# A change to a kernel

A Trainium2 kernel in raw Bass. Each change is traced through the code before it is run; then its result is given, and at the end why.

## The inputs

From the reference program:

~~~python
kernel_name = 'mk_adaln_ffn_d2_seqx_r4_3d198b'
~~~

The reference program's inputs, by name, type and shape:

~~~text
x: float32 [32, 64, 1024]
cond_128: float32 [32, 128]
fside_S_0: float32 [64]
L0_cond_W0: float32 [128, 128]
L0_cond_b0: float32 [128]
L0_cond_W1: float32 [128, 128]
L0_cond_b1: float32 [128]
L0_cond_W2: float32 [128, 8]
L0_cond_b2: float32 [8]
L0_cond_weight: float32 [8, 64, 64, 1]
L0_cond_bias_k: float32 [8, 64]
L0_ffn_weight: float32 [1024, 1024]
L0_ffn_bias: float32 [1024]
L0_ffn_gate_w: float32 [8, 1024]
L0_ffn_in_channel_scale: float32 [8, 1024]
L0_ffn_out_channel_scale: float32 [8, 1024]
L1_cond_weight: float32 [64, 16, 9]
L1_cond_c_weight: float32 [64, 128]
L1_ffn_W: float32 [1024, 1024]
L1_ffn_b: float32 [1024]
L1_ffn_Wq: float32 [256, 1024]
L1_ffn_Wk: float32 [256, 1024]
L1_ffn_A: float32 [8, 16, 1024]
L1_ffn_Bm: float32 [8, 1024, 16]
~~~

## The kernel

This version passes the check below. Parts that the changes do not touch are left out, as marked.

~~~python
from contextlib import ExitStack
import concourse.bass as bass
from concourse import mybir
F32 = mybir.dt.float32
F32R = mybir.dt.float32r
ALU = mybir.AluOpType
ACT = mybir.ActivationFunctionType
AX = mybir.AxisListType
P = 128
B, S, H = 32, 64, 1024
TILES = B * S // P
PAIRS = TILES // 2
L8 = H // P
HALF = 512
E = 8
K8 = 8
R = 16
DK = 32
GROUPS, CG, TAPS = 4, 16, 9
NBG = 2 * GROUPS
NB = P + 1
NQK = 2 * E * DK
NA = E * R
NW = NQK + NA + HALF
C_W0, C_W1, C_W2 = 0, 128, 256
# ... lines 26 to 31 stand in the diff
    x1_dram = nc.dram_tensor("x1_scratch", (TILES * P, H), F32, kind="Internal").ap()
    rows_dram = nc.dram_tensor("token_rows_scratch", (2, B, S), F32, kind="Internal").ap()
    aggb_row = rows_dram[0:1].rearrange("a b s -> a (b s)")
    ctx_row = rows_dram[1:2].rearrange("a b s -> a (b s)")
    ctx = ExitStack()
    with ctx:
        def sb(name, shape, dt=F32):
            return ctx.enter_context(nc.sbuf_tensor(name, shape, dt))
        def sem(name):
            return ctx.enter_context(nc.semaphore(name))
        def sems(name):
            return [sem(f"{name}{p}") for p in range(2)]
        cst = sb("cst", [P, C_END])
        rws = sb("rws", [64, R_END])
        late = sb("late", [P, 2 * L8 * HALF], F32R)
        early = sb("early", [P, 2, L8, NW], F32R)
        lora = sb("lora", [P, 2, H], F32R)
        band = sb("band", [P, 2, 2 * GROUPS, P], F32R)
        stage = sb("stage", [P, 2, NW])
        scale_w = sb("scale_w", [64, H], F32R)
        parts = sb("parts", [P, 2, 2, L8, P], F32R)
        work = sb("work", [P, 4, H])
        xs = sb("xs", [P, 2, H])
        shared = sb("shared", [P, 2 * NBG * NB])
        taps = sb("taps", [P, 2, NBG, NB], F32R)
        bias_bc = sb("bias_bc", [P, H])
        row_bc = sb("row_bc", [P, 2, P])
        routing = sb("routing", [P, 4, 4, E], F32R)
        routing_t = sb("routing_t", [64, P], F32R)
        gate = sb("gate", [P, 64])
        qk = sb("qk", [P, 2, NQK // 2])
        wh = sb("wh", [P, NA])
        wh_t = sb("wh_t", [P, 2, P], F32R)
        hid = sb("hid", [P, 2, B])
        att = sb("att", [B, 64])
        att_t = sb("att_t", [K8, B])
        tok_rows = sb("tok_rows", [B, 2, S])
        signs = late[:, :].rearrange("p (c n) -> p c n", c=L8)
        wlate_s = late[:, :].rearrange("p (a c n) -> p a c n", a=2, c=L8)
        y_t = work[:, 0, :].rearrange("p (c t) -> p c t", c=L8)
        os_sb = work[:, 1, :]
        resid = work[:, 2:4, :]
        mix_w = work[0:K8, :, :].rearrange("k a n -> k (a n)").rearrange("k (o i) -> k o i", o=S)
        agg = shared[:, 0:B * S]
        agg_bo = agg.rearrange("p (b o) -> p b o", b=B)
        raw = shared[:, :].rearrange("p (a n r) -> p a n r", a=2, n=NBG)
        ident = cst[:, C_ID:C_ID + P]
        bank = [ctx.enter_context(nc.psum_tensor(f"bank{k}", [P, HALF], F32)) for k in range(8)]
# ... lines 80 to 85 left out
        x_loaded = sems("x_loaded")
        aggb_loaded = sems("aggb_loaded")
        ctx_loaded = sems("ctx_loaded")
        stage_loaded = sems("stage_loaded")
        stage_hi = sems("stage_hi")
        stage_lo = sems("stage_lo")
# ... lines 92 to 101 left out
        agg_zeroed = sem("agg_zeroed")
        agg_done = sem("agg_done")
        agg_ready = sem("agg_ready")
# ... lines 105 to 107 left out
        y_done = sem("y_done")
        y_biased = sem("y_biased")
        logits_done = sem("logits_done")
# ... lines 111 to 118 left out
        routing_copied = sem("routing_copied")
        in_scale_done = sem("in_scale_done")
        out_scale_done = sem("out_scale_done")
        u_ready = sem("u_ready")
        u_hi = sem("u_hi")
        u_lo = sem("u_lo")
        ffn0_done = sem("ffn0_done")
        out_scale_ready = sem("out_scale_ready")
        scaled = sem("scaled")
        xb_ready = sem("xb_ready")
        x1_ready = sem("x1_ready")
        x1_stored = sems("x1_stored")
        pads_zeroed = sem("pads_zeroed")
        raw_loaded = sems("raw_loaded")
        taps_hi = sem("taps_hi")
        taps_lo = sem("taps_lo")
        conv_done = sem("conv_done")
        z_biased = sem("z_biased")
        z_hi = sem("z_hi")
        z_lo = sem("z_lo")
        qk_done = sem("qk_done")
# ... lines 140 to 142 left out
        score_max = sem("score_max")
        score_exp = sem("score_exp")
        score_rcp = sem("score_rcp")
        weights_ready = sem("weights_ready")
        lora_done = sem("lora_done")
        wh_ready = sem("wh_ready")
        wh_turned = sem("wh_turned")
# ... lines 150 to 155 stand in the diff
        out_stored = sems("out_stored")
        block = ctx.enter_context(nc.Block())
        def tile_rows(dram, t):
            return dram[bass.ds(t * P, P), :]
        @block.sync
        def _(sp):
            def load_x(i, p):
                sp.dma_start(xs[:, p, :], tile_rows(x, 2 * i + p)).then_inc(x_loaded[p], 16)
            def load_row(row, i, p, loaded):
                src = row[0:1, bass.ds((2 * i + p) * P, P)]
                sp.dma_start(row_bc[:, p, :], src.broadcast_to([P, P])).then_inc(loaded[p], 16)
            def load_stage(p, src, n):
                sp.dma_start(stage[:, p, 0:n], src).then_inc(stage_loaded[p], 16)
            sp.dma_start(cst[:, :], consts).then_inc(consts_loaded, 16)
# ... lines 170 to 174 left out
            for c in range(2):
                load_stage(c, wsign[:, c, :], H)
            sp.wait_ge(scale_ready, 1)
            sp.dma_start(bias_bc[:, :], bias0.broadcast_to([P, H])).then_inc(bias0_loaded, 16)
# ... lines 179 to 183 left out
            sp.wait_ge(stage_hi[0], 4)
            load_stage(0, wearly[:, 0, :], NW)
            sp.wait_ge(stage_hi[1], 4)
            load_stage(1, toep, H)
            def store_x1(i, p, both):
                sp.wait_ge(x1_ready, both)
                sp.dma_start(tile_rows(x1_dram, 2 * i + p), resid[:, p, :]).then_inc(x1_stored[p], 16)
            def step0(i, p):
                both = 4 * i + 2 * p + 2
                sp.wait_ge(xb_ready, both)
                sp.wait_ge(y_biased, both)
# ... lines 195 to 197 left out
            sp.wait_ge(stage_hi[1], 5)
            sp.wait_ge(stage_lo[1], 1)
            load_stage(1, bm, H)
            with sp.Fori(0, PAIRS - 1) as i:
                step0(i, 0)
                sp.wait_ge(stage_hi[0], i + 5)
                sp.wait_ge(stage_lo[0], i + 1)
                load_stage(0, wearly[:, bass.ds(i + 1, 1), :].rearrange("p a n -> p (a n)"), NW)
                step0(i, 1)
            last = PAIRS - 1
            for p in range(2):
                sp.wait_ge(y_biased, 4 * last + 2 * p + 2)
                load_row(ctx_row, 0, p, ctx_loaded)
            def load_raw(i, p):
                sp.wait_ge(x1_stored[p], 16 * (i + 1))
                src = tile_rows(x1_dram, 2 * i + p).rearrange("(n c) (l q) -> l c n q", c=CG, l=L8)
                half = L8 // 2
                for lo in range(2):
                    for l in range(half):
                        part = (lo * half + l) * CG
                        at = 1 - lo
                        sp.dma_start(raw[part:part + CG, p, :, at:at + P],
                                     src[(1 - lo) * half + l]).then_inc(raw_loaded[p], 16)
            sp.wait_ge(pads_zeroed, 2)
            load_raw(0, 0)
            load_raw(0, 1)
# ... lines 224 to 244 stand in the diff
            with sp.Fori(0, PAIRS - 1) as i:
                for p in range(2):
                    both = 4 * i + 2 * p + 2
                    sp.wait_ge(taps_lo, both)
                    sp.wait_ge(z_biased, both)
                    load_raw(i + 1, p)
                    load_row(ctx_row, i + 1, p, ctx_loaded)
                    store_out(i, p, both)
# ... lines 253 to 261 stand in the diff
            pe.wait_ge(consts_loaded, 16)
            mm(bank[0][:, 0:B], cst[:, C_W0:C_W0 + P], cst[:, C_CT:C_CT + B], start=True, stop=True).then_inc(mlp_done, 1)
            mm(bank[1][0:B, 0:S], cst[:, C_CT:C_CT + B], cst[:, C_CW:C_CW + S], start=True, stop=True).then_inc(ctx_done, 1)
            pe.wait_ge(mlp_act, 1)
            mm(bank[0][:, B:2 * B], cst[:, C_W1:C_W1 + P], hid[:, 0, :], start=True, stop=True).then_inc(mlp_done, 1)
            pe.wait_ge(mlp_act, 2)
            mm(bank[2][0:B, 0:K8], hid[:, 1, :], cst[:, C_W2:C_W2 + K8], start=True, stop=True).then_inc(mlp_done, 1)
            pe.wait_ge(att_step, 5)
            nc.tensor.transpose(bank[3][0:K8, 0:B], att[:, 32:32 + K8], ident[0:B, 0:B]).then_inc(att_turned, 1)
            pe.wait_ge(att_t_ready, 1)
            pe.wait_ge(rows_loaded, 16)
            mm(bank[0][0:B, 0:S], att_t[:, :], rws[0:K8, R_BK:R_BK + S], start=True, stop=True).then_inc(aggb_done, 1)
# ... lines 274 to 282 stand in the diff
                pe.wait_ge(x_loaded[p], 16 * (i + 1))
                for h in range(2):
                    for c in range(4):
# ... lines 286 to 349 stand in the diff
                period0(i, 0, i, 1)
# ... lines 351 to 405 stand in the diff
            pe.wait_ge(stage_lo[1], 2)
            pe.wait_ge(z_biased, 2)
# ... lines 408 to 434 stand in the diff
            for k in range(2):
                act.wait_ge(mlp_done, k + 1)
                do(hid[:, k, :], bank[0][:, k * B:(k + 1) * B], ACT.Gelu,
                   bias=cst[:, C_B0 + k:C_B0 + k + 1]).then_inc(mlp_act, 1)
            act.wait_ge(att_step, 2)
            do(att[:, 16:16 + K8], att[:, 0:K8], ACT.Exp, bias=att[:, 8:9], accum_out=att[:, 9:10]).then_inc(att_exp, 1)
            act.wait_ge(scales_loaded, 16)
            do(scale_w[:, :], bias_bc[0:64, :], ACT.Copy).then_inc(scale_hi, 1)
            def sign_chunk(c):
                p = c % 2
                act.wait_ge(stage_loaded[p], 16 * (c // 2 + 1))
                do(signs[:, c, :], stage[:, p, 0:H], ACT.Sign).then_inc(stage_hi[p], 1)
# ... lines 447 to 460 stand in the diff
                do(gate[:, 8:16], bank[2][:, 0:E], ACT.Exp, bias=gate[:, 0:1], accum_out=gate[:, 1:2]).then_inc(gate_exp, 1)
# ... lines 462 to 469 stand in the diff
            by_token = lambda a, h: a[:, :, 64 * h:64 * h + 64]
            def copy_out_scale(i, p, reused):
                for h in range(2):
                    act.wait_ge(out_scale_done, 4 * i + 2 * p + h + 1)
                    if reused:
                        act.wait_ge(x1_ready, 4 * i + 2 * p - 1 + h)
                    do(os_sb[:, h * HALF:(h + 1) * HALF], bank[6 + h][:, :], ACT.Copy).then_inc(out_scale_ready, 1)
            def round_stage(p, n, loaded, dst):
                act.wait_ge(stage_loaded[p], loaded)
                do(dst, stage[:, p, 0:n], ACT.Copy).then_inc(stage_hi[p], 1)
            def tile0(i, p, reused=True, fresh=False):
                gate_exps(i, p)
                copy_routing(i, p)
                if not fresh:
                    act.wait_ge(ffn0_done, 4 * i + 2 * p - 2)
                round_parts(i, p, u_ready, u_hi, by_block)
                copy_out_scale(i, p, reused)
            tile0(0, 0, False, True)
            round_stage(1, H, 16 * 5, band[:, 0, :, :].rearrange("p a n -> p (a n)"))
            tile0(0, 1, True, True)
            with act.Fori(0, PAIRS - 1) as i:
                round_stage(0, NW, (i + 5) * 16, early[:, 0, bass.ds(i, 1), :].rearrange("p a n -> p (a n)"))
                tile0(i + 1, 0)
                tile0(i + 1, 1)
            def round_taps(i, p, first=False):
                act.wait_ge(raw_loaded[p], (i + 1) * (16 * L8))
                if not first:
                    act.wait_ge(conv_done, 4 * i + 2 * p)
                do(taps[:, 0, :, :], raw[:, p, :, :], ACT.Copy).then_inc(taps_hi, 1)
            round_taps(0, 0, True)
            round_stage(0, NW, 16 * 12, early[:, 0, L8 - 1, :])
            round_stage(1, H, 16 * 6, lora[:, 0, :])
# ... lines 502 to 512 stand in the diff
                act.wait_ge(score_max, 4 * i + 2 * p + 2)
# ... lines 514 to 522 stand in the diff
                period1(i, 0, i, 1, i + 1)
                period1(i, 1, i + 1, 0, i + 1)
            last = PAIRS - 1
            period1(last, 0, last, 1, None)
            period1(last, 1, None, None, None)
        @block.vector
        def _(dve):
# ... lines 530 to 532 left out
            v.tensor_tensor(tok_rows[:, 1, :], bank[1][0:B, 0:S], rws[0:B, R_FS:R_FS + S], ALU.add).then_inc(tok_rows_ready, 1)
            dve.wait_ge(mlp_done, 3)
            v.tensor_tensor(att[:, 0:K8], bank[2][0:B, 0:K8], rws[0:B, R_B2:R_B2 + K8], ALU.add).then_inc(att_step, 1)
# ... lines 536 to 542 left out
            v.tensor_copy(att_t[:, :], bank[3][0:K8, 0:B]).then_inc(att_t_ready, 1)
            dve.wait_ge(aggb_done, 1)
            v.tensor_copy(tok_rows[:, 0, :], bank[0][0:B, 0:S]).then_inc(tok_rows_ready, 1)
            dve.wait_ge(scale_hi, 1)
            v.tensor_scalar(scale_w[:, :], scale_w[:, :].bitcast(F32), rws[:, R_SG:R_SG + 1], None,
                            ALU.mult).then_inc(scale_signed, 1)
            dve.wait_ge(scale_signed, 1)
            v.scalar_tensor_tensor(scale_w[:, :], bias_bc[0:64, :], rws[:, R_LO:R_LO + 1], scale_w[:, :].bitcast(F32),
                                   ALU.mult, ALU.add).then_inc(scale_ready, 1)
            v.memset(routing[:, 2:4, :, :].bitcast(F32), 0.0).then_inc(routing_zeroed, 1)
            dve.wait_ge(agg_zeroed, 1)
            for k in range(4):
# ... lines 555 to 566 stand in the diff
                t1 = 2 * i + p + 1
                dve.wait_ge(logits_done, t1)
                v.tensor_reduce(gate[:, 0:1], bank[2][:, 0:E], AX.X, ALU.max, negate=True).then_inc(gate_max, 1)
                dve.wait_ge(gate_exp, t1)
                v.reciprocal(gate[:, 4:5], gate[:, 1:2]).then_inc(gate_rcp, 1)
                dve.wait_ge(gate_rcp, t1)
                dve.wait_ge(routing_ready, t1 - 1)
                v.tensor_scalar(gate[:, 32:40], gate[:, 8:16], gate[:, 4:5], None, ALU.mult).then_inc(gate_prob, 1)
                dve.wait_ge(gate_prob, t1)
                prob = gate[:, 32:40].rearrange("p (a b e) -> p a b e", a=1, b=1).broadcast_to([P, 2, 2, E])
                v.tensor_copy(routing[:, 0:2, 0:2, :], prob).then_inc(routing_hi, 1)
                dve.wait_ge(routing_hi, t1)
                v.tensor_tensor(routing[:, 0:2, 2:4, :], prob, routing[:, 0:2, 0:2, :].bitcast(F32),
                                ALU.subtract).then_inc(routing_ready, 1)
            def scale_in(i, p):
                for h in range(2):
                    dve.wait_ge(in_scale_done, 4 * i + 2 * p + h + 1)
# ... lines 584 to 591 stand in the diff
            def scale_out(i, p, h):
                dve.wait_ge(ffn0_done, 4 * i + 2 * p + h + 1)
                dve.wait_ge(out_scale_ready, 4 * i + 2 * p + h + 1)
                o = os_sb[:, h * HALF:(h + 1) * HALF]
                v.tensor_tensor(o, bank[4 + h][:, :], o, ALU.mult).then_inc(scaled, 1)
            by_block = lambda a, h: a[:, 4 * h:4 * h + 4, :]
            by_token = lambda a, h: a[:, :, 64 * h:64 * h + 64]
            def period0(i, p, ni, q, last_y=False):
                add_mix_bias(ni, q)
# ... lines 601 to 603 left out
                route(ni, q)
                scale_out(i, p, 0)
                scale_in(ni, q)
                take_rest(ni, q, u_hi, u_lo, by_block)
                scale_out(i, p, 1)
            add_mix_bias(0, 0, True)
            route(0, 0)
            scale_in(0, 0)
            take_rest(0, 0, u_hi, u_lo, by_block)
            with dve.Fori(0, PAIRS - 1) as i:
                period0(i, 0, i, 1)
                period0(i, 1, i + 1, 0)
# ... lines 616 to 625 stand in the diff
                    v.tensor_tensor(zt, bank[h][:, :].rearrange("p (n l c) -> p n l c", n=4, l=L8),
                                    add.broadcast_to([P, 4, L8, CG]), ALU.add).then_inc(z_biased, 1)
            dve.wait_ge(u_lo, 2 * TILES)
# ... lines 629 to 634 stand in the diff
                v.tensor_tensor(qk[:, 1, :], bank[2][:, 0:NQK // 2], qk[:, 0, :], ALU.mult).then_inc(qk_mult, 1)
                dve.wait_ge(qk_mult, t1)
                v.tensor_reduce(gate[:, 24:32], qk[:, 1, :].rearrange("p (e d) -> p e d", e=E), AX.X,
                                ALU.add).then_inc(scores_ready, 1)
                dve.wait_ge(scores_ready, t1)
                v.tensor_reduce(gate[:, 5:6], gate[:, 24:32], AX.X, ALU.max, negate=True).then_inc(score_max, 1)
                dve.wait_ge(score_max, 2 * t1 - 1)
                v.tensor_scalar(gate[:, 2:3], gate[:, 5:6], float(DK) ** -0.5, None, ALU.mult).then_inc(score_max, 1)
                dve.wait_ge(score_exp, t1)
                v.reciprocal(gate[:, 6:7], gate[:, 3:4]).then_inc(score_rcp, 1)
                dve.wait_ge(score_rcp, t1)
                dve.wait_ge(lora_done, t1)
                w = gate[:, 16:24].rearrange("p (e a) -> p e a", a=1).broadcast_to([P, E, R])
                v.scalar_tensor_tensor(wh[:, :].rearrange("p (e r) -> p e r", e=E), w, gate[:, 6:7],
# ... lines 649 to 659 stand in the diff
                    o = resid[:, p, h * HALF:(h + 1) * HALF]
                    v.tensor_tensor(o, bank[4 + 2 * p + h][:, :], o, ALU.add).then_inc(out_ready, 1)
            with dve.Fori(0, PAIRS - 1) as i:
                period1(i, 0, i, 1)
                period1(i, 1, i + 1, 0)
            period1(last, 0, last, 1)
            period1(last, 1, None, None)
        @block.gpsimd
        def _(pool):
            g = nc.gpsimd
            g.memset(agg, 0.0).then_inc(agg_zeroed, 1)
            def add_bias0(i, p, first_tiles=False):
# ... lines 672 to 674 left out
                g.tensor_tensor(resid[:, p, :], xs[:, p, :], bias_bc[:, :], ALU.add).then_inc(xb_ready, 2)
            def make_x1(i, p):
                pool.wait_ge(xb_ready, 4 * i + 2 * p + 2)
                for h in range(2):
                    pool.wait_ge(scaled, 4 * i + 2 * p + h + 1)
                    cols = slice(h * HALF, (h + 1) * HALF)
                    g.tensor_tensor(resid[:, p, cols], os_sb[:, cols], resid[:, p, cols], ALU.add).then_inc(x1_ready, 1)
            def rest_of_stage(p, n, rounded, dst, hi):
                pool.wait_ge(stage_hi[p], rounded)
                g.tensor_tensor(dst, stage[:, p, 0:n], hi.bitcast(F32), ALU.subtract).then_inc(stage_lo[p], 1)
            pool.wait_ge(agg_done, 4)
# ... lines 686 to 688 left out
            rest_of_stage(1, H, 5, band[:, 1, :, :].rearrange("p a n -> p (a n)"),
                          band[:, 0, :, :].rearrange("p a n -> p (a n)"))
            with pool.Fori(0, PAIRS - 1) as i:
                make_x1(i, 0)
                chunk = [early[:, a, bass.ds(i, 1), :].rearrange("p a n -> p (a n)") for a in range(2)]
                rest_of_stage(0, NW, i + 5, chunk[1], chunk[0])
# ... lines 695 to 697 left out
            last = PAIRS - 1
            def rest_of_taps(i, p):
                pool.wait_ge(taps_hi, 2 * i + p + 1)
                g.tensor_tensor(taps[:, 1, :, :], raw[:, p, :, :], taps[:, 0, :, :].bitcast(F32),
                                ALU.subtract).then_inc(taps_lo, 2)
            make_x1(last, 0)
            rest_of_taps(0, 0)
            rest_of_stage(0, NW, 12, early[:, 1, L8 - 1, :], early[:, 0, L8 - 1, :])
# ... lines 706 to 714 stand in the diff
                g.tensor_tensor(resid[:, p, :], resid[:, p, :], bias_bc[:, :], ALU.add).then_inc(resid_ready, 1)
            with pool.Fori(0, PAIRS - 1) as i:
                for p in range(2):
                    add_bias1(i, p)
                    rest_of_taps(i + 1, p)
            add_bias1(last, 0)
            add_bias1(last, 1)
_INS = ["x", "consts", "rows", "mix", "wsign", "scales", "bias0", "toep", "wearly", "wlate", "bm", "bias1"]
def lay_out(a):
# ... lines 724 to 726 left out
    perm = lambda w, axis: np.moveaxis(np.moveaxis(w, axis, -1).reshape(*np.moveaxis(w, axis, -1).shape[:-1], P, L8)
                                       .swapaxes(-1, -2).reshape(np.moveaxis(w, axis, -1).shape), -1, axis)
    turned = lambda w: w.reshape(w.shape[0], P, L8).transpose(1, 2, 0)
# ... lines 730 to 733 left out
    consts[:, C_CW:C_CW + S] = f["L1_cond_c_weight"].T
    consts[:, C_CT:C_CT + B] = f["cond_128"].T
    consts[:, C_B0] = f["L0_cond_b0"]
    consts[:, C_B1] = f["L0_cond_b1"]
    consts[:, C_GATE:C_GATE + L8 * E] = turned(f["L0_ffn_gate_w"]).reshape(P, L8 * E)
    consts[:, C_ID:C_ID + P] = np.eye(P, dtype=np.float32)
    rows = z(64, R_END)
    rows[0:B, R_B2:R_B2 + K8] = f["L0_cond_b2"]
    rows[0:B, R_FS:R_FS + S] = f["fside_S_0"]
    rows[0:K8, R_BK:R_BK + S] = f["L0_cond_bias_k"]
    is_lo = (np.arange(64) // E) % 2
    rows[:, R_LO] = is_lo
    rows[:, R_SG] = 1 - 2 * is_lo
    mix = f["L0_cond_weight"].reshape(K8, S * S)
# ... lines 748 to 750 left out
    cw = f["L1_cond_weight"].reshape(GROUPS, CG, CG, TAPS)
    toep = z(2, L8, CG, GROUPS, L8, CG)
    for l in range(L8):
        for k in range(TAPS):
            m = l + k
            toep[m // L8, m % L8, :, :, l, :] = cw[:, :, :, k].transpose(2, 0, 1)
    toep = toep.transpose(1, 2, 0, 3, 4, 5).reshape(P, 2 * GROUPS * P)
    w1 = turned(perm(f["L1_ffn_W"], 0))
    wearly = np.concatenate([turned(f["L1_ffn_Wq"]), turned(f["L1_ffn_Wk"]),
                             turned(f["L1_ffn_A"].reshape(NA, H)), w1[:, :, 0:HALF]], axis=2)
    bm = perm(f["L1_ffn_Bm"], 1).transpose(0, 2, 1).reshape(NA, H)
    return dict(x=perm(f["x"], 2).reshape(TILES * P, H), consts=consts, rows=rows, mix=mix, wsign=wsign,
                scales=scales, bias0=perm(f["L0_ffn_bias"], 0)[None], toep=toep, wearly=wearly,
                wlate=w1[:, :, HALF:], bm=bm, bias1=perm(f["L1_ffn_b"], 0)[None])
def kernel(**inputs):
# ... lines 766 to 775 left out
    out = nc.dram_tensor("out_tokens", (TILES * P, H), F32, kind="ExternalOutput").ap()
# ... lines 777 to 779 left out
    return got.reshape(B, S, L8, P).swapaxes(2, 3).reshape(B, S, H)
~~~

## The check

Each version is built for the chip and then run in the instruction-level simulator with its race detector on. The run must end, and the outputs must be finite and agree with the reference within bounds. A version can fail by a data race, a semaphore race, a deadlock, NaN or inf, wrong values, a read of memory that it has not written, or a refusal by the build. The simulator fills memory that was never written with NaN and refuses most reads of bytes that still belong to an earlier tile.

## Change 1, to the kernel above

~~~diff
--- before.py
+++ after.py
@@ -26,6 +26,8 @@
 C_CW, C_CT, C_B0, C_B1 = 264, 328, 360, 361
 C_GATE, C_ID = 362, 426
 C_END = 554
+PRODUCTS = ((0, 0), (0, 1), (1, 0))
+LOGITS_AT, TURN_AT, CONV0_AT = 3, 23, 16
 R_B2, R_FS, R_BK, R_LO, R_SG = 0, 8, 72, 136, 137
 R_END = 138
 def adaln_ffn_kernel(nc, x, consts, rows, mix, wsign, scales, bias0, toep, wearly, wlate, bm, bias1, out):
@@ -150,6 +152,9 @@
         wh_hi = sem("wh_hi")
         wh_lo = sem("wh_lo")
         ffn1_done = sem("ffn1_done")
+        late_loaded = [sem(f"late_loaded{k}") for k in range(4)]
+        late_hi = sem("late_hi")
+        late_lo = sem("late_lo")
         resid_loaded = sems("resid_loaded")
         resid_ready = sem("resid_ready")
         out_ready = sem("out_ready")
@@ -224,21 +229,19 @@
             sp.wait_ge(xb_ready, 2 * TILES)
             sp.dma_start(bias_bc[:, :], bias1.broadcast_to([P, H])).then_inc(bias1_loaded, 16)
             store_x1(last, 0, 4 * last + 2)
+            pairs = wlate.rearrange("q (k c) n -> k q (c n)", c=2)
+            for k in range(2):
+                sp.dma_start(xs[:, k, :], pairs[k]).then_inc(late_loaded[k], 16)
             for p in range(2):
                 sp.wait_ge(stage_hi[p], (12, 6)[p])
                 sp.wait_ge(stage_lo[p], (8, 2)[p])
-                load_stage(p, wlate[:, p, :], HALF)
+                sp.dma_start(stage[:, p, 0:H], pairs[2 + p]).then_inc(late_loaded[2 + p], 16)
             store_x1(last, 1, 4 * last + 4)
             def load_resid(i, p):
                 sp.dma_start(resid[:, p, :], tile_rows(x1_dram, 2 * i + p)).then_inc(resid_loaded[p], 16)
             for p in range(2):
                 sp.wait_ge(x1_stored[p], 16 * PAIRS)
                 load_resid(0, p)
-            for c in range(2, L8):
-                p = c % 2
-                sp.wait_ge(stage_hi[p], (12, 6)[p] + c // 2)
-                sp.wait_ge(stage_lo[p], (8, 2)[p] + c // 2)
-                load_stage(p, wlate[:, c, :], HALF)
             def store_out(i, p, both):
                 sp.wait_ge(out_ready, both)
                 sp.dma_start(tile_rows(out, 2 * i + p), resid[:, p, :]).then_inc(out_stored[p], 16)
@@ -253,9 +256,12 @@
                     sp.wait_ge(out_stored[p], 16 * (i + 1))
                     load_resid(i + 1, p)
             store_out(last, 0, 4 * last + 2)
-            store_out(last, 1, 4 * last + 4)
+            for h in range(2):
+                sp.wait_ge(out_ready, 4 * last + 3 + h)
+                cols = slice(h * HALF, (h + 1) * HALF)
+                sp.dma_start(tile_rows(out, TILES - 1)[:, cols], resid[:, 1, cols]).then_inc(out_stored[1], 16)
             for p in range(2):
-                sp.wait_ge(out_stored[p], 16 * PAIRS)
+                sp.wait_ge(out_stored[p], 16 * (PAIRS + p))
         @block.tensor
         def _(pe):
             mm = nc.tensor.matmul
@@ -274,9 +280,12 @@
             pe.wait_ge(mix_loaded, 16)
             for o in range(S):
                 k, at = 4 + o // 16, (o % 16) * B
-                for h in range(2):
-                    last = mm(bank[k][64 * h:64 * h + 64, at:at + B], mix_w[:, o, :], att_t[:, :],
+                if o < S - 1:
+                    last = mm(bank[k][:, at:at + B], mix_w[:, o:o + 2, :].rearrange("k o i -> k (o i)"), att_t[:, :],
                               start=True, stop=True)
+                else:
+                    mm(bank[k][0:64, at:at + B], mix_w[:, o, :], att_t[:, :], start=True, stop=True)
+                    last = mm(bank[k][64:128, at:at + B], mix_w[:, 0, :], att_t[:, :], start=True, stop=True)
                 if o % 16 == 15:
                     last.then_inc(agg_done, 1)
             def product_y(i, p):
@@ -286,64 +295,69 @@
                         at = (4 * h + c) * P
                         last = mm(bank[h][:, c * P:(c + 1) * P], xs[:, p, at:at + P],
                                   agg[:, bass.ds((2 * i + p) * P, P)], start=True, stop=True)
-                last.then_inc(y_done, 1)
-            def product_logits(i, p):
-                pe.wait_ge(y_biased, 4 * i + 2 * p + 2)
-                for c in range(L8):
-                    last = mm(bank[2][:, 0:E], y_t[:, c, :], cst[:, C_GATE + c * E:C_GATE + (c + 1) * E],
-                              start=(c == 0), stop=(c == L8 - 1))
-                last.then_inc(logits_done, 1)
-            def product_scales(i, p):
+                    last.then_inc(y_done, 1)
+            def logits_step(i, p, c):
+                if c % 4 == 0:
+                    pe.wait_ge(y_biased, 4 * i + 2 * p + 1 + c // 4)
+                last = mm(bank[2][:, 0:E], y_t[:, c, :], cst[:, C_GATE + c * E:C_GATE + (c + 1) * E],
+                          start=(c == 0), stop=(c == L8 - 1), skip_group_check=True)
+                if c == L8 - 1:
+                    last.then_inc(logits_done, 1)
+            def turn_routing(i, p):
                 pe.wait_ge(routing_ready, 2 * i + p + 1)
                 nc.tensor.transpose(bank[3][:, 0:P], routing[:, :, :, :].bitcast(F32).rearrange("p a b e -> p (a b e)"),
                                     ident).then_inc(routing_turned, 1)
-                pe.wait_ge(routing_copied, 2 * i + p + 1)
-                for h in range(2):
-                    for c in range(4):
-                        at = (4 * h + c) * P
-                        last = mm(bank[2 + h][:, c * P:(c + 1) * P], scale_w[0:32, at:at + P], routing_t[0:32, :],
-                                  start=True, stop=True)
+            def in_scale_step(i, p, c):
+                if c == 0:
+                    pe.wait_ge(routing_copied, 2 * i + p + 1)
+                last = mm(bank[2 + c // 4][:, c % 4 * P:(c % 4 + 1) * P], scale_w[0:32, c * P:(c + 1) * P],
+                          routing_t[0:32, :], start=True, stop=True, skip_group_check=True)
+                if c % 4 == 3:
                     last.then_inc(in_scale_done, 1)
+            def product_out_scale():
                 for h in range(2):
                     mm(bank[6 + h][:, :], routing_t[32:64, :], scale_w[32:64, h * HALF:(h + 1) * HALF],
                        start=True, stop=True).then_inc(out_scale_done, 1)
-            def product_ffn0(p, h, blocks):
-                for c in blocks:
-                    for a in range(2):
-                        last = mm(bank[4 + h][:, :], parts[:, p, a, c, :], signs[:, c, h * HALF:(h + 1) * HALF],
-                                  start=(c == 0 and a == 0), stop=(c == L8 - 1 and a == 1))
-                if blocks[-1] == L8 - 1:
+            def ffn0_step(i, p, k, first_tile=False):
+                h, c, a = k // 16, k % 16 // 2, k % 2
+                if k in (0, 8):
+                    pe.wait_ge(u_hi, 4 * i + 2 * p + 1 + k // 8)
+                    pe.wait_ge(u_lo, 4 * i + 2 * p + 1 + k // 8)
+                if k % 16 == 0 and not first_tile:
+                    pe.wait_ge(scaled, 4 * i + 2 * p - 1 + h)
+                if first_tile and h == 0 and a == 0:
+                    pe.wait_ge(stage_hi[c % 2], c // 2 + 1)
+                last = mm(bank[4 + h][:, :], parts[:, p, a, c, :], signs[:, c, h * HALF:(h + 1) * HALF],
+                          start=(k % 16 == 0), stop=(k % 16 == 15), skip_group_check=True)
+                if k % 16 == 15:
                     last.then_inc(ffn0_done, 1)
-            first, second = range(L8 // 2), range(L8 // 2, L8)
-            def ffn0_a(i, p, first_tile=False):
-                pe.wait_ge(u_hi, 4 * i + 2 * p + 2)
-                pe.wait_ge(u_lo, 4 * i + 2 * p + 2)
-                if not first_tile:
-                    pe.wait_ge(scaled, 4 * i + 2 * p - 1)
-                product_ffn0(p, 0, first)
-            def ffn0_b(i, p):
-                product_ffn0(p, 0, second)
-                pe.wait_ge(scaled, 4 * i + 2 * p)
-                product_ffn0(p, 1, first)
             pe.wait_ge(agg_ready, 8)
             product_y(0, 0)
-            product_logits(0, 0)
+            for c in range(L8):
+                logits_step(0, 0, c)
             pe.wait_ge(scale_ready, 1)
             pe.wait_ge(routing_zeroed, 1)
-            product_scales(0, 0)
+            turn_routing(0, 0)
+            for c in range(L8):
+                in_scale_step(0, 0, c)
+            product_out_scale()
             def period0(i, p, ni, q, first_tile=False):
                 pe.wait_ge(y_biased, 4 * i + 2 * p + 2)
                 product_y(ni, q)
-                if first_tile:
-                    for k in range(2):
-                        pe.wait_ge(stage_hi[k], 4)
-                ffn0_a(i, p, first_tile)
-                pe.wait_ge(u_ready, 4 * i + 2 * p + 2)
-                product_logits(ni, q)
-                ffn0_b(i, p)
+                for k in range(32):
+                    ffn0_step(i, p, k, first_tile)
+                    if k == LOGITS_AT:
+                        pe.wait_ge(u_ready, 4 * i + 2 * p + 2)
+                    if LOGITS_AT <= k < LOGITS_AT + L8:
+                        logits_step(ni, q, k - LOGITS_AT)
+                    if k == TURN_AT:
+                        turn_routing(ni, q)
+                    if k >= 26:
+                        in_scale_step(ni, q, k - 26)
+                for c in range(6, L8):
+                    in_scale_step(ni, q, c)
                 pe.wait_ge(out_scale_ready, 4 * i + 2 * p + 2)
-                product_scales(ni, q)
-                product_ffn0(p, 1, second)
+                product_out_scale()
             period0(0, 0, 0, 1, True)
             period0(0, 1, 1, 0)
             with pe.Fori(1, PAIRS - 1) as i:
@@ -351,55 +365,65 @@
                 period0(i, 1, i + 1, 0)
             last_i = PAIRS - 1
             period0(last_i, 0, last_i, 1)
-            def product_conv(i, p):
-                pe.wait_ge(taps_hi, 2 * i + p + 1)
-                pe.wait_ge(taps_lo, 4 * i + 2 * p + 2)
-                for n in range(NBG):
-                    dst = bank[n // 4][:, (n % 4) * P:(n % 4 + 1) * P]
-                    k = 0
-                    for s in range(2):
-                        for a, b in ((0, 0), (0, 1), (1, 0)):
-                            last = mm(dst, taps[:, a, n, s:s + P], band[:, b, s * GROUPS + n % 4, :],
-                                      start=(k == 0), stop=(k == 5))
-                            k += 1
-                    if n % 4 == 3:
-                        last.then_inc(conv_done, 1)
-            ffn0_a(last_i, 1)
-            ffn0_b(last_i, 1)
-            pe.wait_ge(y_biased, 2 * TILES)
-            pe.wait_ge(stage_hi[1], 5)
-            pe.wait_ge(stage_lo[1], 1)
-            product_conv(0, 0)
-            product_ffn0(1, 1, second)
-            def split_product(dst, lhs, rhs, blocks, start, stop):
-                n = len(blocks)
-                for j, c in enumerate(blocks):
-                    for k, (a, b) in enumerate(((0, 0), (0, 1), (1, 0))):
-                        last = mm(dst, lhs(a, c), rhs(b, c), start=(start and j == 0 and k == 0),
-                                  stop=(stop and j == n - 1 and k == 2))
-                return last
-            blocks = list(range(L8))
-            def period1(i, p, ni, q):
-                zp = lambda a, c: parts[:, p, a, c, :]
+            def conv_step(i, p, j):
+                if j == 0:
+                    pe.wait_ge(taps_hi, 2 * i + p + 1)
+                    pe.wait_ge(taps_lo, 4 * i + 2 * p + 2)
+                n, s, (a, b) = j // 6, j % 6 // 3, PRODUCTS[j % 3]
+                last = mm(bank[n // 4][:, (n % 4) * P:(n % 4 + 1) * P], taps[:, a, n, s:s + P],
+                          band[:, b, s * GROUPS + n % 4, :], start=(j % 6 == 0), stop=(j % 6 == 5), skip_group_check=True)
+                if j % 24 == 23:
+                    last.then_inc(conv_done, 1)
+            for k in range(32):
+                ffn0_step(last_i, 1, k)
+                if k == CONV0_AT:
+                    pe.wait_ge(y_biased, 2 * TILES)
+                    pe.wait_ge(stage_hi[1], 5)
+                    pe.wait_ge(stage_lo[1], 1)
+                if k >= CONV0_AT:
+                    per = 48 // (32 - CONV0_AT)
+                    for j in range(per * (k - CONV0_AT), per * (k - CONV0_AT + 1)):
+                        conv_step(0, 0, j)
+            def z_step(dst, w, p, k, close=True):
+                c, (a, b) = k // 3, PRODUCTS[k % 3]
+                return mm(dst, parts[:, p, a, c, :], w(b, c), start=(k == 0), stop=(close and k == 23),
+                          skip_group_check=True)
+            def period1(i, p, ni, q, late_ready=None):
                 pe.wait_ge(z_hi, 4 * i + 2 * p + 2)
                 pe.wait_ge(z_lo, 4 * i + 2 * p + 2)
-                split_product(bank[2][:, :], zp, lambda b, c: early[:, b, c, 0:NQK], blocks, True, True).then_inc(qk_done, 1)
-                split_product(bank[3][:, 0:NA], zp, lambda b, c: early[:, b, c, NQK:NQK + NA], blocks, True, True)\
-                    .then_inc(lora_done, 1)
-                if ni is not None:
-                    product_conv(ni, q)
-                o0, o1 = bank[4 + 2 * p], bank[5 + 2 * p]
-                split_product(o0[:, :], zp, lambda b, c: early[:, b, c, NQK + NA:NW], blocks, True, False)
+                for k in range(24):
+                    last_qk = z_step(bank[2][:, :], lambda b, c: early[:, b, c, 0:NQK], p, k)
+                    if k == 23:
+                        last_qk.then_inc(qk_done, 1)
+                    last_h = z_step(bank[3][:, 0:NA], lambda b, c: early[:, b, c, NQK:NQK + NA], p, k)
+                    if k == 23:
+                        last_h.then_inc(lora_done, 1)
+                o = [bank[4 + 2 * p], bank[5 + 2 * p]]
+                j = 0
+                for k in range(24):
+                    z_step(o[0][:, :], lambda b, c: early[:, b, c, NQK + NA:NW], p, k, False)
+                    for _ in range(2 if k < 8 else 1):
+                        if ni is not None:
+                            conv_step(ni, q, j)
+                        j += 1
                 pe.wait_ge(wh_ready, 2 * i + p + 1)
                 nc.tensor.transpose(bank[3][:, 0:P], wh[:, :], ident).then_inc(wh_turned, 1)
-                return zp, o0, o1
-            def period1_end(i, p, zp, o0, o1):
-                split_product(o1[:, :], zp, lambda b, c: wlate_s[:, b, c, :], blocks, True, False)
+                if late_ready:
+                    pe.wait_ge(late_hi, 4)
+                    pe.wait_ge(late_lo, 4)
+                for k in range(24):
+                    z_step(o[1][:, :], lambda b, c: wlate_s[:, b, c, :], p, k, False)
+                    if j < 48:
+                        if ni is not None:
+                            conv_step(ni, q, j)
+                        j += 1
                 pe.wait_ge(wh_hi, 2 * i + p + 1)
                 pe.wait_ge(wh_lo, 2 * i + p + 1)
-                for h, o in enumerate((o0, o1)):
-                    split_product(o[:, :], lambda a, c: wh_t[:, a, :], lambda b, c: lora[:, b, h * HALF:(h + 1) * HALF],
-                                  [0], False, True).then_inc(ffn1_done, 1)
+                for h in range(2):
+                    for k, (a, b) in enumerate(PRODUCTS):
+                        last = mm(o[h][:, :], wh_t[:, a, :], lora[:, b, h * HALF:(h + 1) * HALF],
+                                  start=False, stop=(k == 2), skip_group_check=True)
+                    last.then_inc(ffn1_done, 1)
             pe.wait_ge(stage_hi[0], 12)
             pe.wait_ge(stage_lo[0], 8)
             pe.wait_ge(stage_hi[1], 6)
@@ -408,27 +432,23 @@
             pe.wait_ge(scaled, 2 * TILES)
             pe.wait_ge(u_ready, 2 * TILES)
             pe.wait_ge(out_scale_ready, 2 * TILES)
-            rest = period1(0, 0, 0, 1)
-            for p in range(2):
-                pe.wait_ge(stage_hi[p], (12, 6)[p] + 4)
-                pe.wait_ge(stage_lo[p], (8, 2)[p] + 4)
-            period1_end(0, 0, *rest)
+            period1(0, 0, 0, 1, True)
             def gates(i, p):
                 pe.wait_ge(qk_mult, 2 * i + p)
                 pe.wait_ge(z_biased, 4 * i + 2 * p + 2)
             gates(0, 1)
-            period1_end(0, 1, *period1(0, 1, 1, 0))
+            period1(0, 1, 1, 0)
             with pe.Fori(1, PAIRS - 1) as i:
                 for p in range(2):
                     gates(i, p)
                     pe.wait_ge(out_ready, 4 * i + 2 * p - 2)
-                    period1_end(i, p, *period1(i, p, i + p, 1 - p))
+                    period1(i, p, i + p, 1 - p)
             gates(last_i, 0)
             pe.wait_ge(out_ready, 4 * last_i - 2)
-            period1_end(last_i, 0, *period1(last_i, 0, last_i, 1))
+            period1(last_i, 0, last_i, 1)
             gates(last_i, 1)
             pe.wait_ge(out_ready, 4 * last_i)
-            period1_end(last_i, 1, *period1(last_i, 1, None, None))
+            period1(last_i, 1, None, None)
         @block.scalar
         def _(act):
             do = nc.scalar.activation
@@ -447,14 +467,7 @@
                 if c + 2 < L8:
                     act.wait_ge(stage_hi[p], c // 2 + 1)
                     act.dma_start(stage[:, p, 0:H], wsign[:, c + 2, :]).then_inc(stage_loaded[p], 16)
-            for c in range(2):
-                sign_chunk(c)
-            for k in range(4):
-                act.wait_ge(agg_zeroed, 1)
-                act.wait_ge(agg_done, k + 1)
-                src = bank[4 + k][64:128, :].rearrange("p (o b) -> p b o", b=B)
-                do(agg_bo[64:128, 1::2, 16 * k:16 * k + 16], src[:, 1::2, :], ACT.Copy).then_inc(agg_ready, 1)
-            for c in range(2, L8):
+            for c in range(L8):
                 sign_chunk(c)
             def gate_exps(i, p):
                 act.wait_ge(gate_max, 2 * i + p + 1)
@@ -462,8 +475,8 @@
             def copy_routing(i, p):
                 act.wait_ge(routing_turned, 2 * i + p + 1)
                 do(routing_t[:, :], bank[3][0:64, 0:P], ACT.Copy).then_inc(routing_copied, 1)
-            def round_parts(i, p, ready, done, cols):
-                for h in range(2):
+            def round_parts(i, p, ready, done, cols, halves=(0, 1)):
+                for h in halves:
                     act.wait_ge(ready, 4 * i + 2 * p + h + 1)
                     do(cols(parts[:, p, 0], h), cols(y_t, h), ACT.Copy).then_inc(done, 1)
             by_block = lambda a, h: a[:, 4 * h:4 * h + 4, :]
@@ -502,11 +515,11 @@
             act.wait_ge(ffn0_done, 2 * TILES - 2)
             round_parts(0, 0, z_biased, z_hi, by_token)
             round_taps(0, 1)
-            for c in range(L8):
-                p = c % 2
-                if c == 0:
-                    act.wait_ge(ffn0_done, 2 * TILES)
-                round_stage(p, HALF, 16 * ((12, 6)[p] + c // 2 + 1), wlate_s[:, 0, c, :])
+            act.wait_ge(ffn0_done, 2 * TILES)
+            for k in range(4):
+                act.wait_ge(late_loaded[k], 16)
+                src = xs[:, k, :] if k < 2 else stage[:, k - 2, 0:H]
+                do(wlate_s[:, 0, 2 * k:2 * k + 2, :].rearrange("p c n -> p (c n)"), src, ACT.Copy).then_inc(late_hi, 1)
             def period1(i, p, ni, q, nni):
                 act.wait_ge(qk_done, 2 * i + p + 1)
                 do(qk[:, 0, :], bank[2][:, NQK // 2:NQK], ACT.Copy).then_inc(k_copied, 1)
@@ -514,9 +527,11 @@
                 do(gate[:, 16:24], gate[:, 24:32], ACT.Exp, bias=gate[:, 2:3], scale=float(DK) ** -0.5,
                    accum_out=gate[:, 3:4]).then_inc(score_exp, 1)
                 if ni is not None:
-                    round_parts(ni, q, z_biased, z_hi, by_token)
+                    round_parts(ni, q, z_biased, z_hi, by_token, (0,))
                 act.wait_ge(wh_turned, 2 * i + p + 1)
                 do(wh_t[:, 0, :], bank[3][:, 0:P], ACT.Copy).then_inc(wh_hi, 1)
+                if ni is not None:
+                    round_parts(ni, q, z_biased, z_hi, by_token, (1,))
                 if nni is not None:
                     round_taps(nni, p)
             with act.Fori(0, PAIRS - 1) as i:
@@ -555,12 +570,18 @@
                 dve.wait_ge(agg_done, k + 1)
                 src = bank[4 + k][0:64, :].rearrange("p (o b) -> p b o", b=B)
                 v.tensor_copy(agg_bo[0:64, 0::2, 16 * k:16 * k + 16], src[:, 0::2, :]).then_inc(agg_ready, 1)
+                src = bank[4 + k][64:128, :].rearrange("p (o b) -> p b o", b=B)
+                n = 16 if k < 3 else 15
+                ins = v.tensor_copy(agg_bo[64:128, 1::2, 16 * k + 1:16 * k + 1 + n], src[:, 1::2, 0:n])
+                if k == 3:
+                    ins = v.tensor_copy(agg_bo[64:128, 1::2, 0:1], src[:, 1::2, 15:16])
+                ins.then_inc(agg_ready, 1)
             def add_mix_bias(i, p, first_tile=False):
-                dve.wait_ge(y_done, 2 * i + p + 1)
                 dve.wait_ge(aggb_loaded[p], 16 * (i + 1))
                 if not first_tile:
                     dve.wait_ge(u_lo, 4 * i + 2 * p)
                 for h in range(2):
+                    dve.wait_ge(y_done, 4 * i + 2 * p + h + 1)
                     v.tensor_tensor(y_t[:, 4 * h:4 * h + 4, :], bank[h][:, :].rearrange("p (c t) -> p c t", c=4),
                                     row_bc[:, p:p + 1, :].broadcast_to([P, 4, P]), ALU.add).then_inc(y_biased, 1)
             def route(i, p):
@@ -584,8 +605,8 @@
                     y_h = y_t[:, 4 * h:4 * h + 4, :]
                     v.tensor_tensor(y_h, bank[2 + h][:, :].rearrange("p (c t) -> p c t", c=4), y_h,
                                     ALU.mult).then_inc(u_ready, 1)
-            def take_rest(i, p, rounded, done, cols):
-                for h in range(2):
+            def take_rest(i, p, rounded, done, cols, halves=(0, 1)):
+                for h in halves:
                     dve.wait_ge(rounded, 4 * i + 2 * p + h + 1)
                     v.tensor_tensor(cols(parts[:, p, 1], h), cols(y_t, h), cols(parts[:, p, 0], h).bitcast(F32),
                                     ALU.subtract).then_inc(done, 1)
@@ -616,10 +637,10 @@
             last = PAIRS - 1
             period0(last, 0, last, 1, True)
             scale_out(last, 1, 0)
-            def add_context(i, p):
+            def add_context(i, p, halves=(0, 1)):
                 dve.wait_ge(ctx_loaded[p], 16 * (i + 1))
                 dve.wait_ge(z_lo, 4 * i + 2 * p)
-                for h in range(2):
+                for h in halves:
                     dve.wait_ge(conv_done, 4 * i + 2 * p + h + 1)
                     zt = y_t[:, :, 64 * h:64 * h + 64].rearrange("p l (n c) -> p n l c", c=CG)
                     add = row_bc[:, p:p + 1, 64 * h:64 * h + 64].rearrange("p l (n c) -> p n l c", c=CG)
@@ -629,6 +650,14 @@
             add_context(0, 0)
             take_rest(0, 0, z_hi, z_lo, by_token)
             scale_out(last, 1, 1)
+            def rest_of_late(k):
+                dve.wait_ge(late_hi, k + 1)
+                cols = slice(2 * k, 2 * k + 2)
+                hi, lo = (wlate_s[:, a, cols, :].rearrange("p c n -> p (c n)") for a in range(2))
+                src = xs[:, k, :] if k < 2 else stage[:, k - 2, 0:H]
+                v.tensor_tensor(lo, src, hi.bitcast(F32), ALU.subtract).then_inc(late_lo, 1)
+            rest_of_late(1)
+            rest_of_late(3)
             def period1(i, p, ni, q):
                 t1 = 2 * i + p + 1
                 dve.wait_ge(k_copied, t1)
@@ -649,11 +678,14 @@
                                        bank[3][:, 0:NA].rearrange("p (e r) -> p e r", e=E),
                                        ALU.mult, ALU.mult).then_inc(wh_ready, 1)
                 if ni is not None:
-                    add_context(ni, q)
-                    take_rest(ni, q, z_hi, z_lo, by_token)
+                    add_context(ni, q, (0,))
                 dve.wait_ge(wh_hi, t1)
                 v.tensor_tensor(wh_t[:, 1, :], bank[3][:, 0:P], wh_t[:, 0, :].bitcast(F32),
                                 ALU.subtract).then_inc(wh_lo, 1)
+                if ni is not None:
+                    take_rest(ni, q, z_hi, z_lo, by_token, (0,))
+                    add_context(ni, q, (1,))
+                    take_rest(ni, q, z_hi, z_lo, by_token, (1,))
                 dve.wait_ge(resid_ready, t1)
                 for h in range(2):
                     dve.wait_ge(ffn1_done, 4 * i + 2 * p + h + 1)
@@ -706,9 +738,11 @@
             rest_of_stage(1, H, 6, lora[:, 1, :], lora[:, 0, :])
             make_x1(last, 1)
             rest_of_taps(0, 1)
-            for c in range(L8):
-                p = c % 2
-                rest_of_stage(p, HALF, (12, 6)[p] + c // 2 + 1, wlate_s[:, 1, c, :], wlate_s[:, 0, c, :])
+            for k in (0, 2):
+                pool.wait_ge(late_hi, k + 1)
+                hi, lo = (wlate_s[:, a, 2 * k:2 * k + 2, :].rearrange("p c n -> p (c n)") for a in range(2))
+                src = xs[:, k, :] if k < 2 else stage[:, k - 2, 0:H]
+                g.tensor_tensor(lo, src, hi.bitcast(F32), ALU.subtract).then_inc(late_lo, 1)
             pool.wait_ge(bias1_loaded, 16)
             def add_bias1(i, p):
                 pool.wait_ge(resid_loaded[p], 16 * (i + 1))
~~~

### Trace

1. The diff in order.
- Constants PRODUCTS, LOGITS_AT=3, TURN_AT=23, CONV0_AT=16 and sems late_loaded[4], late_hi, late_lo.
- SP: wlate comes as four 1024-column pairs into xs and stage; the last store is split in halves.
- PE: 128-column agg matmuls; y_done per half; logits, in-scale and conv steps interleaved with ffn0 and z products; period1 merged with period1_end.
- ACT: agg copies removed; four late rounds; round_parts split.
- DVE: odd agg copies; y_done per half; rest_of_late(1),(3); halves split around wh_lo.
- Pool: late rests 0 and 2.

2. Agg values. For o<63 the stationary operand is `mix_w[:, o:o+2, :]`, 8x128, so rows 0:64 of block o hold product o and rows 64:128 hold product o+1. DVE copies odd batches to `16 * k + 1:16 * k + 1 + n`. For k=0, blocks 0..15 go to columns 1..16. For k=3, n=15 gives 49..63, and block 15, made with `mix_w[:, 0, :]`, goes to column 0. All 64 columns are written once.

3. Agg semaphores. DVE makes 2 increments for each of 4 k, so agg_ready is 8, as PE waits. At k=3 the first odd copy has no increment. Does the second's increment cover it? The Trainium skill's VectorE page says the next op starts only once the pipe has emptied, and its PSUM page says the Vector queue is strict FIFO. Neither copy reads the other. The zeroing is ordered by DVE's agg_zeroed wait, so nothing is lost with ACT's removed wait.

4. y_done. Totals become 2 per tile; `dve.wait_ge(y_done, 4 * i + 2 * p + h + 1)` gives 1,2 then 3,4. PE may write bank 1 while DVE reads bank 0: different banks. Before the next product_y, PE waits y_biased 4i+2p+2. The left-out lines near step0 follow an xb_ready and y_biased wait for the full tile.

5. PE period0, tile 0. Step k=0 needs u_hi/u_lo 1, k=8 needs 2. At k=3 u_ready 2 frees banks 2 and 3; logits run at k=3..10 into bank 2. At k=23 routing_ready 2 is awaited: DVE's route needs logits_done (k=10) and gate_exp, neither behind k=23. In-scale c=0..5 run at k=26..31, c=6,7 afterwards, after routing_copied, so ACT's reads of banks 2 and 3 are over. Signs chunk c has `stage_hi[c % 2]` >= c//2+1 on the first tile.

6. Could ffn0 accumulation be broken by the interleaving? It is in bank 4 or 5, while logits, transpose and in-scale use 2 and 3. The PSUM page clears bits per bank and quadrant, so no open sum is touched. In-scale groups sharing a bank are single complete matmuls in disjoint columns.

7. Cycle check for a middle tile t. PE needs scaled 2t-1 at k=0 and 2t at k=16, both from DVE's previous period. DVE scale_out(0) needs k=15, scale_in needs c=3 and c=7, scale_out(1) needs k=31. Out-scale follows out_scale_ready 2t+2, which ACT posts after x1_ready of tile t-1. No edge points back.

8. Last ffn0. At k=16, y_biased 32 and the band waits precede conv; per=3, so j=0..47 over k=16..31. Conv uses banks 0 and 1, ffn0 uses 5. taps_lo 2 comes from Pool after make_x1(14th tile), whose scaled values came from period0(last,0). It closes.

9. Late buffers. xs is overwritten after xb_ready 32 and y_biased of the last two tiles, so both Pool and PE have read it. Stage counts: stage_hi[0]=4+7+1=12, stage_lo[0]=8, stage_hi[1]=4+1+1=6, stage_lo[1]=2. These match the SP waits. The pairs view is [4,128,1024], and pair k matches chunks 2k and 2k+1. Each pair has its own DMA semaphore.

10. `late` aliases signs. ACT waits ffn0_done 32 before the first late write; DVE and Pool wait late_hi k+1, so the lo half is also behind it and behind the load. late_lo has two producers; does some wait accept either? The only one is 4, the whole total. Outputs are F32R with F32 sources, on SBUF, legal for all three engines.

11. Can the late work hang? DVE reaches rest_of_late after scale_out(last,1,1), so Pool's make_x1(last,1) is fed. ACT gets there after round_taps(0,1), needing conv_done 2 and raw_loaded[1], neither after late work. SP loads late pairs before store_x1(last,1) but waits only on earlier rounds. PE waits late_hi 4 and late_lo 4 just before the o[1] loop.

12. period1 conv counts. The o[0] loop issues 16 plus 16, j=0..31; the o[1] loop issues 32..47. conv_done first comes at j=23, before the transpose; the second at j=47, after it. DVE: half 0, wh_hi, wh_lo, take_rest half 0, then half 1. ACT: half 0, wh_turned, wh_hi, half 1, taps. Is anything before wh_hi tied to j=47? Only half 0 is needed, so no cycle. PE's o[1] loop needs only wh_ready, not wh_lo.

13. Buffer reuse in period1, tile t. Parts for t+1 overwrite those of t-1; ACT waits z_biased, fed by a conv issued after t-1's products, and the TensorE page has matmuls completing in order. y_t half 0 waits z_lo 2(t+1). Bank 3 is rewritten after wh_lo, bank 2 after qk_mult, banks 0/1 after z_biased. Output banks wait out_ready 2t-2 in the loop; for t=15 that is 28=4*7. Taps tile t+2 waits conv_done 2t+4.

14. qk and lora groups are open together but in banks 2 and 3; o[0] with conv is 4 or 6 against 0/1. Each ffn1 half ends with one increment, totals unchanged.

15. Final stores: out_stored[1] gets 7+2=9 increments of 16, awaited as 16*(8+1); out_stored[0] gets 8. Both stores may be in flight at once, but only the total is awaited. Halves wait out_ready 31 and 32.

16. Weighing. No cycle, unordered pair or miscount appeared. The riskiest new access is the late weights written over signs from three engines, closed by `act.wait_ge(ffn0_done, 2 * TILES)` and the late_hi waits. The uncounted agg copy is the residual doubt, covered by Vector order. The forecast is a pass.

Verdict before the run: it passes the check (chance of passing: 83 in 100).

### Result

The version passed the check.

## Why change 1 passed

A near version failed with a semaphore race:

~~~text
SemaphoreRace: Activation (I-2082) waits for semaphore $181 late_loaded0 >= 16, which can be met by SP (I-173) (incremented it to 16) and also by SP (I-177) (incremented it to 32): on hardware the wait may pass after either.
~~~

From that version to this one:

~~~diff
--- before.py
+++ after.py
@@ -153,5 +153,5 @@
         wh_lo = sem("wh_lo")
         ffn1_done = sem("ffn1_done")
-        late_loaded = sems("late_loaded")
+        late_loaded = [sem(f"late_loaded{k}") for k in range(4)]
         late_hi = sem("late_hi")
         late_lo = sem("late_lo")
@@ -236,5 +236,5 @@
                 sp.wait_ge(stage_hi[p], (12, 6)[p])
                 sp.wait_ge(stage_lo[p], (8, 2)[p])
-                sp.dma_start(stage[:, p, 0:H], pairs[2 + p]).then_inc(late_loaded[p], 16)
+                sp.dma_start(stage[:, p, 0:H], pairs[2 + p]).then_inc(late_loaded[2 + p], 16)
             store_x1(last, 1, 4 * last + 4)
             def load_resid(i, p):
@@ -518,5 +518,5 @@
             act.wait_ge(ffn0_done, 2 * TILES)
             for k in range(4):
-                act.wait_ge(late_loaded[k % 2], 16 * (k // 2 + 1))
+                act.wait_ge(late_loaded[k], 16)
                 src = xs[:, k, :] if k < 2 else stage[:, k - 2, 0:H]
                 do(wlate_s[:, 0, 2 * k:2 * k + 2, :].rearrange("p c n -> p (c n)"), src, ACT.Copy).then_inc(late_hi, 1)
~~~

The easiest place to break is the set of four wlate pair loads. SP issues `xs[:, k, :]` for k = 0 and 1, then two `stage` loads. Those later loads wait only for `stage_hi` 12 or 6 and `stage_lo` 8 or 2. Earlier rounds and rests reach these values, so nothing makes a stage load wait until ACT has passed its wait on the matching xs load, or until that xs load has landed.

The near version put pairs 0 and 2 on `late_loaded[0]`, and 1 and 3 on `late_loaded[1]`. Its message names Activation I-2082 waiting for late_loaded0 >= 16, which SP I-173 (to 16) or SP I-177 (to 32) can meet. These are likely the xs load of pair 0 and the stage load of pair 2.

The DMA page gives the chip side: each DMA's 16 increments come from engines that finish independently, so two in flight on one semaphore can fill the count early. ACT could then round an xs pair that has not fully landed.

Here `late_loaded = [sem(f"late_loaded{k}") for k in range(4)]` and `act.wait_ge(late_loaded[k], 16)` give each wait one possible source. The deciding rule comes from the message and that page. The two final half stores share `out_stored[1]`, but their only wait is for the whole total, 16 * 9 = 144.

The trace in hindsight. The forecast was right. Step 9 decided it with "Each pair has its own DMA semaphore", but did not say why sharing would fail, and step 16 ranked the overwrite of signs as the main risk instead.

Step 3 is false in "the next op starts only once the pipe has emptied". The VectorE page adds that a next op that is not held starts earlier, and that the drain is no data-visibility fence. The run shows that the checker accepts the uncounted copy; the chip was not run.

Step 8's "14th tile" is false: `make_x1(last, 0)` is tile index 14, the fifteenth. Its scaled counts are 29 and 30.

Step 4 rested partly on left-out lines. In the simulator, the result settles the doubts about cycles and buffer reuse.

To carry over. When a change issues several DMA loads ahead of their consumer, check whether two that can be in flight together increment one semaphore that is awaited at an intermediate count; give each its own, await only the total, or order the later load after that wait or after the earlier load's completion.
